# A change to a kernel

A Trainium2 kernel in raw Bass. Each change is traced through the code before it is run; then its result is given, and at the end why.

## The inputs

From the reference program:

~~~python
kernel_name = 'mk_adaln_ffn_d2_seqx_r4_6b55d6'
~~~

The reference program's inputs, by name, type and shape:

~~~text
x: float32 [16, 256, 512]
cond_2048: float32 [16, 512]
L0_cond_rms_weight: float32 [512]
L0_cond_Wk: float32 [512, 512]
L0_cond_Wo: float32 [512, 512]
L0_cond_ln_gamma: float32 [512]
L0_cond_ln_beta: float32 [512]
L0_ffn_w1: float32 [2048, 512]
L0_ffn_w2: float32 [2048, 512]
L0_ffn_w3: float32 [512, 2048]
L1_ffn_Wr: float32 [512, 8]
L1_ffn_We: float32 [8, 512, 512]
L1_ffn_be: float32 [8, 512]
~~~

## The kernel

This version passes the check below. Parts that the changes do not touch are left out, as marked.

~~~python
from contextlib import ExitStack
import concourse.bass as bass
from concourse import mybir
F32 = mybir.dt.float32
F32R = mybir.dt.float32r
# ... lines 6 to 11 stand in the diff
P = 128
QD = 32
NQ = P // QD
QMAX = 127.0
CLIP = 1e-5
RMS_EPS = 1e-6
def adaln_ffn_moe(nc, x, cond, taps, rms_w, WkT, WoT, gamma, beta, w1T, w2T, w3T, Wr, We, be, out):
    B, S, D = x.shape
    FF = w1T.shape[1]
    E = We.shape[0]
    K = taps.shape[1]
    TOK = B * S
    NT = TOK // P
    TB = S // P
    BLK = 8
    NBLK = B * BLK
    KD = D // P
    KF = FF // P
    CH = 512
    NC = FF // CH
    NI = D // NQ
    GI = 16
    NG = NI // GI
# ... lines 35 to 40 stand in the diff
        def sem(name):
            return ctx.enter_context(nc.semaphore(name))
        def dram(name, shape):
            return nc.dram_tensor(name, shape, F32, kind="Internal").ap()
        proj_d = dram("proj_scratch", (B, D))
# ... lines 46 to 51 stand in the diff
            n = 4 if dt in (F32, F32R) else 2
            size = n
            for s in shape[1:]:
                size *= s
            assert at >= 0 and at + size // 4 <= words, (name, at, size, words)
            return nc.alloc_sbuf_tensor_at(name, list(shape), dt, offset=base + 4 * at)
        a_x, a_w12, a_w3, a_T = 0, NT * D, NT * D + KD * FF, NT * D + KD * FF + KF * D // 2
        a_h = a_T + NI * WIN
        X = place("X", a_x, [P, NT, D])
        XP = place("XP", a_x, [P, NBLK, NI])
        W12 = place("W12", a_w12, [P, KD, 2 * FF], BF16)
# ... lines 63 to 73 left out
        a_s = a_h + 4 * FF
# ... lines 75 to 93 left out
        IDF = place("IDF", a, [P, P])
        IDB = place("IDB", a + P, [P, P], BF16)
        sm = place("sm", a + P + P // 2, [P, 96])
        R = place("R", a_w3, [P, D])
# ... lines 98 to 107 left out
        AMX = place("AMX", a_w3 + 7 * D + 3 * P + B, [P, B])
        ATT = place("ATT", a_w3 + 7 * D + 3 * P + 2 * B, [P, KD * B])
        DOT, KSS, KRS, SCO, ATC = (sm[:, 64 + i:65 + i] for i in range(5))
        GMX, GSM = sm[0:1, 70:70 + B], EROW[:, 2 * P:2 * P + B]
# ... lines 112 to 114 left out
        HMS, HR, HM, HO, HI, HQ, OD, RSTD = (col(8 + i) for i in range(8))
        MV = [sm[:, 32 + 2 * t:34 + 2 * t] for t in range(2)]
        BS = [sm[:, 36 + 6 * t:42 + 6 * t] for t in range(2)]
        WSUM, WMEAN, WSC = ([sm[:, 48 + 3 * i + w:49 + 3 * i + w] for w in range(3)] for i in range(3))
# ... lines 119 to 151 stand in the diff
        TR = [bank[4].bitcast(BF16), bank[5].bitcast(BF16)]
        DN = bank[6]
        TY = bank[7].bitcast(BF16)
        x_in = [sem(f"x_in{i}") for i in range(8)]
        att_in, wo_in, norm_in, taps_in, taps_out = sem("att_in"), sem("wo_in"), sem("norm_in"), sem("taps_in"), sem("taps_out")
        w_in = [[sem(f"w_in{w}_{c}") for c in range(4)] for w in range(3)]
        T_in, proj_out = sem("T_in"), sem("proj_out")
        pj_in = [sem(f"pj_in{t}") for t in range(2)]
        x1_out = [sem(f"x1_out{t}") for t in range(2)]
        xp_in, z_out = sem("xp_in"), sem("z_out")
        const = sem("const")
        repr_sum, repr_ev, repr_T, repr_Tev, keys_done = sem("repr_sum"), sem("repr_ev"), sem("repr_T"), sem("repr_Tev"), sem("keys_done")
        rwq_done, kss_done, dot_done, krs_done = sem("rwq_done"), sem("kss_done"), sem("dot_done"), sem("krs_done")
        sco_done, row_done, soft_v, soft_e, colT_done = sem("sco_done"), sem("row_done"), sem("soft_v"), sem("soft_e"), sem("colT_done")
        att_v, att_pe, att_copy, proj_pe, proj_ev = sem("att_v"), sem("att_pe"), sem("att_copy"), sem("proj_pe"), sem("proj_ev")
        att_pool = sem("att_pool")
        w_abs, w_tot, w_step, w_round, w_tern = (sem(n) for n in ("w_abs", "w_tot", "w_step", "w_round", "w_tern"))
        sum_done, stats_done, mv_done, gam_done, y_done, ymax_done = (sem(n) for n in ("sum_done", "stats_done", "mv_done", "gam_done", "y_done", "ymax_done"))
        ysq_done, rstd_done, yo_done, yi_done, yq_done = (sem(n) for n in ("ysq_done", "rstd_done", "yo_done", "yi_done", "yq_done"))
        yint_done, yqt_done, tr1_done, qyt_done = (sem(n) for n in ("yint_done", "yqt_done", "tr1_done", "qyt_done"))
        pool_a = sem("pool_a")
        g_done, u_done, silu_done, hm_done = (sem(n) for n in ("g_done", "u_done", "silu_done", "hm_done"))
        hsq_done, hmax_done, ho_done, hi_done, hq_done = (sem(n) for n in ("hsq_done", "hmax_done", "ho_done", "hi_done", "hq_done"))
        pool_h = sem("pool_h")
        hint_done, qh_done, tr2_done, qt_done, down_done, x1_done = (sem(n) for n in ("hint_done", "qh_done", "tr2_done", "qt_done", "down_done", "x1_done"))
# ... lines 177 to 189 stand in the diff
                slot(n, n % TB, n == 0, False)
            with eng.Fori(2, B - 1) as b:
                for t in range(TB):
                    slot(b * TB + t, t, False, False)
            for t in range(TB):
# ... lines 195 to 201 stand in the diff
            sp.dma_start(QB[:], bass.AP(cond.tensor, D, [[0, P], [1, D]])).then_inc(att_in, 16)
            for i in range(8):
                w = NT // 8
                sp.dma_start(X[:, w * i:w * i + w, :], x.rearrange("b (u p) d -> p (b u) d", p=P)[:, w * i:w * i + w, :]) \
                    .then_inc(x_in[i], 16)
            sp.dma_start(GAM[:], bass.AP(gamma.tensor, 0, [[0, P], [1, D]])).then_inc(norm_in, 16)
            sp.dma_start(BET[:], bass.AP(beta.tensor, 0, [[0, P], [1, D]])).then_inc(norm_in, 16)
            sp.wait_ge(const, 8)
            sp.dma_start(TZ[:, :, WIN - K:WIN], taps.rearrange("(k p) u -> p k u", p=P)).then_inc(taps_in, 16)
# ... lines 211 to 218 left out
            sp.dma_start(proj_d, PROJ[0:B, :]).then_inc(proj_out, 16)
            sp.wait_ge(proj_out, 16)
            def load_pj(n, t):
# ... lines 222 to 224 left out
                sp.dma_start(PJ[t][:], bass.AP(proj_d.tensor, b * D, [[0, P], [1, D]])).then_inc(pj_in[t], 16)
            def store_x1(n, t):
                sp.wait_ge(x1_done, n + 1)
                sp.dma_start(x1_d[bass.ds(n * P, P), :], X1[t][:]).then_inc(x1_out[t], 16)
            def load_xp(b):
                for t in range(TB):
                    sp.wait_ge(x1_out[t], 16 * b + 16)
                for j in range(NQ):
                    src = bass.AP(x1_d.tensor, b * S * D + j * NI, [[D, QD], [QD * D, BLK], [1, NI]])
                    sp.dma_start(XP[QD * j:QD * j + QD, bass.ds(b * BLK, BLK), :], src).then_inc(xp_in, 16)
# ... lines 235 to 238 left out
            for j in range(NQ):
                src = bass.AP(taps_d.tensor, j * NI * PADW, [[1, QD], [PADW, NI], [1, WIN]])
                sp.dma_start(T[QD * j:QD * j + QD, :, :], src).then_inc(T_in, 16)
# ... lines 242 to 245 left out
            with sp.Fori(1, B - 1) as b:
# ... lines 247 to 250 left out
                store_x1(b * TB, 0)
            store_x1(NT - 3, 1)
            load_xp(B - 2)
            store_x1(NT - 2, 0)
# ... lines 255 to 295 stand in the diff
            pool.memset(SELW[:], 1.0).then_inc(const, 1)
            pool.memset(MHALF, -0.5).then_inc(const, 1)
            pool.memset(TZ[:], 0.0).then_inc(const, 1)
            pool.wait_ge(const, 4)
            pool.affine_select(out=IDF[:], in_=ONES[:], compare_op=ALU.is_equal, fill=0.0, base=0,
                               pattern=[[-1, P]], channel_multiplier=1).then_inc(const, 1)
            pool.affine_select(out=SELW[:], in_=SELW[:], compare_op=ALU.is_ge, fill=0.0, base=QD * (P - NQ),
                               pattern=[[-QD, 2 * P - NQ]], channel_multiplier=1).then_inc(const, 1)
            pool.affine_select(out=MSK[:], in_=ONES[:, 0:B], compare_op=ALU.is_ge, fill=0.0, base=0,
                               pattern=[[-BLK, B]], channel_multiplier=1).then_inc(const, 1)
            pool.wait_ge(const, 7)
            pool.affine_select(out=SELW[:], in_=SELW[:], compare_op=ALU.is_ge, fill=0.0, base=QD - 1 - QD * (P - NQ),
                               pattern=[[QD, 2 * P - NQ]], channel_multiplier=-1)
            pool.affine_select(out=MSK[:], in_=MSK[:], compare_op=ALU.is_ge, fill=0.0, base=BLK - 1,
                               pattern=[[BLK, B]], channel_multiplier=-1)
            pool.tensor_copy(IDB[:], IDF[:]).then_inc(const, 1)
            pool.wait_ge(kss_done, 1)
            pool.tensor_scalar(KRS, KSS, 1.0 / D, RMS_EPS, ALU.mult, ALU.add).then_inc(att_pool, 1)
            pool.wait_ge(att_pool, 1)
            pool.tensor_tensor(KRS, KRS, MHALF, ALU.pow).then_inc(krs_done, 1)
            def reg(value):
                return value if isinstance(value, int) else pool.to_reg(value)
            def rstd(n, t):
# ... lines 319 to 321 left out
                pool.tensor_scalar(RSTD[t], MV[t][:, 1:2], 1.0, RMS_EPS, ALU.mult, ALU.add).then_inc(pool_a, 1)
                pool.wait_ge(pool_a, 7 * n + 1)
                pool.tensor_tensor(RSTD[t], RSTD[t], MHALF, ALU.pow).then_inc(rstd_done, 1)
            def y_scales(n, t):
# ... lines 326 to 330 left out
                pool.tensor_scalar(YR[t], YMS[t], 1.0 / D, RMS_EPS, ALU.mult, ALU.add).then_inc(pool_a, 1)
# ... lines 332 to 351 left out
            def h_scales(n, t):
# ... lines 353 to 360 left out
                pool.tensor_scalar(HR[t], HMS[t], OU[t], OU[t], ALU.mult, ALU.mult).then_inc(pool_h, 1)
                pool.wait_ge(const, 8)
                pool.wait_ge(pool_h, step2)
                pool.tensor_scalar(HR[t], HR[t], 1.0 / FF, RMS_EPS, ALU.mult, ALU.add).then_inc(pool_h, 1)
# ... lines 365 to 367 left out
                pool.tensor_tensor(HR[t], HR[t], OU[t], ALU.mult).then_inc(pool_h, 1)
                pool.wait_ge(pool_h, 7 * n + 4)
                pool.wait_ge(hmax_done, n + 1)
                pool.tensor_tensor(HO[t], HR[t], HM[t], ALU.mult).then_inc(pool_h, 1)
# ... lines 372 to 376 left out
                pool.tensor_scalar(HO[t], HO[t], 1.0 / QMAX, None, ALU.mult).then_inc(ho_done, 1)
                pool.wait_ge(hi_done, n + 1)
                pool.tensor_tensor(HQ[t], HR[t], HI[t], ALU.mult).then_inc(hq_done, 1)
                if not early(n):
                    pool.wait_ge(x1_done, n - 1)
                pool.tensor_tensor(OD[t], HO[t], WMEAN[2], ALU.mult).then_inc(pool_h, 1)
            rstd(0, 0)
            y_scales(0, 0)
            def slot(n, t, first, last):
                if not last:
                    rstd(n + 1, 1 - t)
                    y_scales(n + 1, 1 - t)
                h_scales(n, t)
            over_tiles(pool, slot)
            pool.wait_ge(x1_done, NT)
            pool.memset(BD[1][:], 0.0).then_inc(bd_zero, 1)
# ... lines 393 to 402 stand in the diff
            for w, (wT, st) in enumerate(((w1T, stage0), (w2T, stage1))):
                for c in range(KD):
                    act.dma_start(st[:, c, :], wT[P * c:P * c + P, :]).then_inc(w_in[w][c], 16)
            act.dma_start(WoS[:], WoT.rearrange("(k p) d -> p k d", p=P)).then_inc(wo_in, 16)
# ... lines 407 to 417 left out
            nc.scalar.copy(RT[:].rearrange("p k m -> p (k m)"), bank[7]).then_inc(repr_Tev, 1)
            act.wait_ge(keys_done, 1)
            nc.scalar.activation(KJ[:], bank[5], ACT.Square, accum_out=KSS).then_inc(kss_done, 1)
# ... lines 421 to 423 left out
            nc.scalar.copy(ATT[:], bank[7][:, 256:256 + KD * B]).then_inc(att_copy, 1)
            act.wait_ge(proj_pe, 1)
            nc.scalar.copy(PROJ[0:B, :], bank[4][0:B, :]).then_inc(proj_ev, 1)
# ... lines 427 to 433 left out
            def evac_tr1(n, t):
                act.wait_ge(tr1_done, n + 1)
                nc.scalar.copy(QyT[t][:].rearrange("p k m -> p (k m)"), TY[:, 0:D]).then_inc(qyt_done, 1)
# ... lines 437 to 449 left out
            def square_h(n, t):
                act.wait_ge(hm_done, NC * (n + 1))
                act.wait_ge(ysq_done, n + 2 if not (isinstance(n, int) and n == NT - 1) else NT)
# ... lines 453 to 455 left out
            def slot(n, t, first, last):
                silu(n, t, 0)
                silu(n, t, 1)
                if not first:
                    evac_tr2(n - 1)
                silu(n, t, 2)
                silu(n, t, 3)
                if not last:
                    square_y(n + 1, 1 - t)
                square_h(n, t)
                if not last:
                    evac_tr1(n + 1, 1 - t)
# ... lines 468 to 476 left out
            act.wait_ge(z_done, 4 * NG)
            def z_copy(n, t):
                if not early(n):
                    act.wait_ge(zt_pe, n - 1)
                nc.scalar.copy(ZC[t][:].rearrange("p q c -> p (q c)"),
                               XP[:, bass.ds(n * NQ, NQ), :].rearrange("p q c -> p (q c)")).then_inc(zc_done, 1)
            for t in range(TB):
                act.wait_ge(x1_out[t], 16 * B)
            z_copy(0, 0)
            z_copy(1, 1)
            with act.Fori(1, B) as b:
                z_copy(b * TB, 0)
# ... lines 489 to 509 stand in the diff
            nc.vector.tensor_tensor(RW[:], RW[:], QB[:], ALU.mult).then_inc(rwq_done, 1)
            def ternary(w):
                dve.wait_ge(w_tot, w + 1)
                if w == 2:
                    dve.wait_ge(ysq_done, 1)
                nc.vector.tensor_reduce(WSUM[w], bank[6][:, 4 * w:4 * w + 4], AX.X, ALU.add).then_inc(w_step, 1)
                dve.wait_ge(w_step, 3 * w + 1)
                nc.vector.tensor_scalar(WMEAN[w], WSUM[w], 1.0 / WCOUNT, CLIP, ALU.mult, ALU.max).then_inc(w_step, 1)
# ... lines 518 to 521 left out
                for c in range(4):
                    if w == 2:
                        dst = W3[:].rearrange("p k d -> p (k d)")[:, FF * c:FF * c + FF]
                    else:
                        dst = W12[:, c, FF * w:FF * w + FF]
                    if w or c:
                        dve.wait_ge(w_tern, 4 * w + c)
                    nc.vector.tensor_scalar(TMP[:], st[:, c, :], WSC[w], 1.0, ALU.mult, ALU.min).then_inc(w_round, 1)
                    dve.wait_ge(w_round, 4 * w + c + 1)
                    nc.vector.tensor_scalar(dst, TMP[:], -1.0, None, ALU.max).then_inc(w_tern, 1)
            ternary(0)
            dve.wait_ge(repr_sum, 1)
            nc.vector.tensor_copy(R[:], bank[5]).then_inc(repr_ev, 1)
# ... lines 535 to 537 left out
            nc.vector.tensor_tensor_reduce(QB[:], bank[5], RW[:], 1.0, 0.0, ALU.mult, ALU.add, DOT).then_inc(dot_done, 1)
            dve.wait_ge(dot_done, 1)
            dve.wait_ge(krs_done, 1)
            nc.vector.tensor_tensor(SCO, DOT, KRS, ALU.mult).then_inc(sco_done, 1)
            dve.wait_ge(row_done, 1)
            row = bank[7][0:1, 0:P].rearrange("o (b k) -> o b k", k=BLK)
            nc.vector.tensor_reduce(GMX, row, AX.X, ALU.max).then_inc(soft_v, 1)
# ... lines 545 to 629 left out
            def slot(n, t, first, last):
                h_mul(n, t, 0)
                if not last:
                    front_1(n + 1, 1 - t)
                h_mul(n, t, 1)
                if not last:
                    front_2(n + 1, 1 - t)
                h_mul(n, t, 2)
                if not last:
                    front_3(n + 1, 1 - t)
                h_mul(n, t, 3)
                if not last:
                    front_4(n + 1, 1 - t)
                h_max(n, t)
                if not last:
                    front_5(n + 1, 1 - t)
                h_quant(n, t)
                if not first:
                    x1_add(n - 1, 1 - t)
# ... lines 649 to 666 left out
            for t in range(TB):
                dve.wait_ge(x1_out[t], 16 * B)
            def z_turned(n, t):
                dve.wait_ge(zt_pe, n + 1)
                if not early(n):
                    dve.wait_ge(lg_done, n - 1)
                nc.vector.tensor_copy(ZT[t][:].rearrange("p j (q u) -> p q j u", q=NQ),
                                      bank[4 + t].rearrange("p (q j u) -> p q j u", q=NQ, j=NQ)).then_inc(zt_done, 1)
# ... lines 675 to 679 left out
            def wide(m):
                return m[:].rearrange("p (n o) -> p n o", o=1).broadcast_to([P, NT, E])
            step = [0]
            def v(i):
                step[0] += 1
                i.then_inc(route_v, 1)
                dve.wait_ge(route_v, step[0])
            dve.wait_ge(lg_done, NT)
            dve.wait_ge(route_p, 1)
            v(nc.vector.tensor_copy(CAND[:], IOE[:].bitcast(I32)))
            v(nc.vector.tensor_scalar(IOE[:], CAND[:], -float(E), None, ALU.add))
            v(nc.vector.tensor_copy(LG[:].rearrange("p n e -> p (n e)"), bank[6][:, 0:NR]))
            v(nc.vector.tensor_reduce(M1[:], LG[:], AX.X, ALU.max))
            v(nc.vector.tensor_tensor(OH1[:], LG[:], wide(M1), ALU.is_equal))
            v(nc.vector.tensor_tensor(CAND[:], OH1[:], IOE[:], ALU.mult))
            v(nc.vector.tensor_reduce(S1[:], CAND[:], AX.X, ALU.min))
            v(nc.vector.tensor_tensor(OH1[:], IOE[:], wide(S1), ALU.is_equal))
            v(nc.vector.scalar_tensor_tensor(out=L2[:], in0=OH1[:], scalar=-3e38, in1=LG[:], op0=ALU.mult, op1=ALU.add))
            v(nc.vector.tensor_reduce(M2[:], L2[:], AX.X, ALU.max))
            v(nc.vector.tensor_tensor(OH2[:], L2[:], wide(M2), ALU.is_equal))
            v(nc.vector.tensor_tensor(CAND[:], OH2[:], IOE[:], ALU.mult))
# ... lines 701 to 754 stand in the diff
            for n in range(NT):
                if n % (NT // 8) == 0:
                    pe.wait_ge(x_in[n // (NT // 8)], 16)
                o = P - NQ - NQ * n
                i = nc.tensor.matmul(bank[5], SELW[:, o:o + P], X[:, n, :], start=(n == 0), stop=(n == NT - 1))
# ... lines 760 to 777 left out
            nc.tensor.matmul(bank[7][0:1, 0:P], SCO, IDF[:], start=True, stop=True).then_inc(row_done, 1)
            pe.wait_ge(soft_v, 5)
            nc.tensor.matmul(bank[7][:, P:P + 1], ROWS[:], ONES[0:1, 0:1], start=True, stop=True).then_inc(colT_done, 1)
# ... lines 781 to 836 left out
            def slot(n, t, first, last):
                up(n, t, 0)
                up(n, t, 1)
                if not first:
                    turn_h(n - 1)
                up(n, t, 2)
                up(n, t, 3)
                if not first:
                    down(n - 1)
                if not last:
                    turn_y(n + 1, 1 - t)
# ... lines 848 to 871 left out
            pe.wait_ge(z_done, 4 * NG)
            pe.wait_ge(route_in, 16)
            def turn_z(n, t):
                pe.wait_ge(zc_done, n + 1)
# ... lines 876 to 880 left out
            def logits(n, t):
# ... lines 882 to 885 left out
                i.then_inc(lg_done, 1)
# ... lines 887 to 891 left out
            with pe.Fori(1, B - 1) as b:
                for t in range(TB):
                    turn_z(b * TB + t + 1, 1 - t)
                    logits(b * TB + t, t)
# ... lines 896 to 932 stand in the diff
    from concourse.bass_utils import run_bass_kernel_spmd
    arrays = {
        "x": inputs["x"],
        "cond": inputs["cond_2048"],
# ... lines 937 to 959 left out
~~~

## The check

Each version is built for the chip and then run in the instruction-level simulator with its race detector on. The run must end, and the outputs must be finite and agree with the reference within bounds. A version can fail by a data race, a semaphore race, a deadlock, NaN or inf, wrong values, a read of memory that it has not written, or a refusal by the build. The simulator fills memory that was never written with NaN and refuses most reads of bytes that still belong to an earlier tile.

## Change 1, to the kernel above

~~~diff
--- before.py
+++ after.py
@@ -6,6 +6,7 @@
 BF16 = mybir.dt.bfloat16
 I16 = mybir.dt.int16
 I32 = mybir.dt.int32
+U32 = mybir.dt.uint32
 ALU = mybir.AluOpType
 ACT = mybir.ActivationFunctionType
 AX = mybir.AxisListType
@@ -35,6 +36,12 @@
     WIN = 2 * QD
     PADW = 3 * QD
     WCOUNT = float(D * FF)
+    NK = 2 * NT
+    MT = NK + E
+    UN = 4
+    NGR = NT // UN
+    CC = NK // 4
+    assert MT % UN == 0
     assert S // BLK == QD and TB == 2 and KD == NQ and NBLK == P and K <= QD and D == CH
     ctx = ExitStack()
     with ctx:
@@ -46,6 +53,7 @@
         taps_d = dram("taps_scratch", (D, PADW))
         x1_d = dram("x1_scratch", (TOK, D))
         z_d = dram("z_scratch", (TOK, D))
+        y_d = dram("y_scratch", (2 * TOK + P, D))
         base = (nc.sbuf_base + 31) // 32 * 32
         words = (nc.sbuf_usable_end - base) // 4
         def place(name, at, shape, dt=F32):
@@ -119,33 +127,62 @@
         MHALF = sm[:, 57:58]
         WPART = place("WPART", a_w3 + 7 * D + 3 * P + 2 * B + KD * B, [P, 12])
         NEXP = KD * D
-        WH = [place(f"WH{e}", 2 * e * NEXP, [P, KD, D], F32R) for e in range(E)]
-        WL = [place(f"WL{e}", (2 * e + 1) * NEXP, [P, KD, D], F32R) for e in range(E)]
-        a = 2 * E * NEXP
-        assert a <= a_T + NI * WIN // 2 and a + 2 * NEXP <= a_h
-        WST = [place(f"WST{i}", a + NEXP * i, [P, KD, D]) for i in range(2)]
-        ZR = [place(f"ZR{i}", a_h + D * i, [P, D]) for i in range(2)]
-        X1C = [place(f"X1C{i}", a_h + D * (2 + i), [P, D]) for i in range(2)]
-        ZH = [place(f"ZH{i}", a_h + D * (4 + i), [P, KD, P], F32R) for i in range(2)]
-        ZL = [place(f"ZL{i}", a_h + D * (6 + i), [P, KD, P], F32R) for i in range(2)]
-        BEV = place("BEV", a_h + 8 * D, [2, E * D])
+        W2 = place("W2", 0, [P, E, 2, KD, D], F32R)
+        def where(e):
+            return (e + E // 2) % E
+        WRAW = [place(f"WRAW{e}", (2 * where(e) + 1) * NEXP, [P, KD, D]) for e in range(E)]
+        a = a_T + NI * WIN // 2
+        assert a == 2 * E * NEXP and CC * P <= UN * D and a + 2 * UN * D <= a_h
+        AOH = [place(f"AOH{i}", a + CC * P // 2 * i, [P, CC, P], BF16) for i in range(2)]
+        ZR = [place(f"ZR{i}", a + UN * D + D * i, [P, D]) for i in range(UN)]
+        YS = [place(f"YS{i}", a_h + D * i, [P, D]) for i in range(UN)]
+        ZH = [place(f"ZH{i}", a_h + D * (UN + i), [P, KD, P], F32R) for i in range(2)]
+        ZL = [place(f"ZL{i}", a_h + D * (UN + 2 + i), [P, KD, P], F32R) for i in range(2)]
+        BEB = place("BEB", a_h + 8 * D, [P, E, D])
+        X1C = place("X1C", 0, [P, NT, D])
+        YC = [[place(f"YC{i}_{k}", NT * D + (2 * i + k) * UN * D, [P, UN, D]) for k in range(2)] for i in range(NGR // 2)]
         a = a_s
         ZC = [place(f"ZC{i}", a + D * i, [P, NQ, NI]) for i in range(2)]
         ZT = [place(f"ZT{i}", a + D * (2 + i), [P, NQ, NI]) for i in range(2)]
-        a += 4 * D
-        BEP = place("BEP", a_s, [2, E * D], F32R)
+        BOH = [place(f"BOH{i}", a + CC * MT * i, [P, CC, 2, MT], BF16) for i in range(2)]
+        a += CC * MT * 2
+        GE = place("GE", a, [1, MT, E])
+        a += MT * E
+        MW = (MT + 7) // 8 * 8
+        TEF, TEK, TSUM, TPAD, TTOK = (place(n, a + MW * i, [1 if i < 2 else P, MT]) for i, n in
+                                      enumerate(("TEF", "TEK", "TSUM", "TPAD", "TTOK")))
+        a += 5 * MW
+        TEXP, TPLC, IDG, IDS = (place(n, a + MW * i, [1 if i < 2 else P, MT], I32) for i, n in
+                                enumerate(("TEXP", "TPLC", "IDG", "IDS")))
+        a += 4 * MW
+        IXG, IXS = ([place(f"{n}{i}", a + 8 * (UN * j + i), [P, 1], I32) for i in range(UN)] for j, n in enumerate(("IXG", "IXS")))
+        assert a + 16 * UN <= a_s + 8 * D
         NR = NT * E
         LG, L2, OH1, OH2, CAND, IOE = (place(n, a_s + 8 * D + NR * i, [P, NT, E]) for i, n in
                                        enumerate(("LG", "L2", "OH1", "OH2", "CAND", "IOE")))
+        SA, SB = LG, L2
         a = a_s + 8 * D + 6 * NR
-        GATE = place("GATE", a, [P, NR])
-        a += NR
         M1, M2, S1, S2, EX, P1, P2 = (place(n, a + NT * i, [P, NT]) for i, n in
                                       enumerate(("M1", "M2", "S1", "S2", "EX", "P1", "P2")))
-        WRS = place("WRS", a + 7 * NT, [P, KD, E])
-        BMK = place("BMK", a + 7 * NT + KD * E, [2, 2])
-        ONF = place("ONF", a + 7 * NT + KD * E + 8, [2, P])
-        ONR = place("ONR", a + 7 * NT + KD * E + 8 + P, [2, P], F32R)
+        a += 7 * NT
+        WRS = place("WRS", a, [P, KD, E])
+        a += KD * E
+        CNT = place("CNT", a, [P, NT, E], BF16)
+        TRI, ONB, IOSB = (place(n, a + NR // 2 + P // 2 * i, [P, P], BF16) for i, n in enumerate(("TRI", "ONB", "IOSB")))
+        a += NR // 2 + 3 * P // 2
+        IOS = place("IOS", a, [P, P], I32)
+        IOSF = place("IOSF", a + P, [P, P])
+        a += 2 * P
+        TEI = place("TEI", a, [P, E], I32)
+        TE, ENDA, ENDB, STA = (place(n, a + E * (1 + i), [P, E]) for i, n in enumerate(("TE", "ENDA", "ENDB", "STA")))
+        PIDI = place("PIDI", a + 5 * E, [P, 2], I32)
+        PIDX = place("PIDX", a + 6 * E, [P, 2])
+        a += 7 * E
+        POS, MTF = (place(n, a + NK * i, [P, NK]) for i, n in enumerate(("POS", "MTF")))
+        MTI = place("MTI", a + 2 * NK, [P, NK], I32)
+        SLB, MTB = (place(n, a + 3 * NK + NK // 2 * i, [P, NK], BF16) for i, n in enumerate(("SLB", "MTB")))
+        a += 4 * NK
+        assert a <= a_s + 8 * D + 5 * (D // 2) + 2 * D + FF // 2 + KD * PADW
         PS = ctx.enter_context(nc.psum_tensor("PS", [P, 8, CH], F32))
         bank = [PS[:, i, :] for i in range(8)]
         GP, UP = [bank[0], bank[2]], [bank[1], bank[3]]
@@ -177,13 +214,17 @@
         bd_zero, bd_done, conv_done, z_done = sem("bd_zero"), sem("bd_done"), sem("conv_done"), sem("z_done")
         zc_done, zt_pe, zt_done, lg_done = sem("zc_done"), sem("zt_pe"), sem("zt_done"), sem("lg_done")
         route_in, route_v, route_e = sem("route_in"), sem("route_v"), sem("route_e")
-        route_p = sem("route_p")
-        we_in = [sem(f"we_in{i}") for i in range(2)]
-        wh_done, wl_done, be_in, be_done, gate_done = sem("wh_done"), sem("wl_done"), sem("be_in"), sem("be_done"), sem("gate_done")
-        zr_in = [sem(f"zr_in{t}") for t in range(2)]
-        x1c_in = [sem(f"x1c_in{t}") for t in range(2)]
-        out_done = [sem(f"out_done{t}") for t in range(2)]
-        trz_done, zh_done, zl_done, exp_done, mix_done = (sem(n) for n in ("trz_done", "zh_done", "zl_done", "exp_done", "mix_done"))
+        route_p, cnt_done, pre_done = sem("route_p"), sem("cnt_done"), sem("pre_done")
+        oh_done, tab_done, slots_done = sem("oh_done"), sem("tab_done"), sem("slots_done")
+        we_in = [sem(f"we_in{e}") for e in range(E // 2)]
+        wh_done, wl_pool, wl_dve, be_in = sem("wh_done"), sem("wl_pool"), sem("wl_dve"), sem("be_in")
+        ix_done = sem("ix_done")
+        zr_in = [sem(f"zr_in{i}") for i in range(UN)]
+        y_out = [sem(f"y_out{i}") for i in range(UN)]
+        trz_done, zh_done, zl_done, exp_done, ys_done = (sem(n) for n in ("trz_done", "zh_done", "zl_done", "exp_done", "ys_done"))
+        x1c_in, yc_in = ([sem(f"{n}{i}") for i in range(NGR // 2)] for n in ("x1c_in", "yc_in"))
+        out_done = sem("out_done")
+        mix_a, mix_done = sem("mix_a"), sem("mix_done")
         block = ctx.enter_context(nc.Block())
         def over_tiles(eng, slot):
             for n in range(2 * TB):
@@ -195,7 +236,15 @@
                 slot(NT - TB + t, t, False, t == TB - 1)
         def early(n):
             return isinstance(n, int) and n < 2
-        EORD = [4, 5, 6, 7, 0, 1, 2, 3]
+        def over_slots(eng, slot):
+            for m in range(UN):
+                slot(m, m, True, False)
+            with eng.Fori(1, MT // UN - 1) as g:
+                for i in range(UN):
+                    slot(g * UN + i, i, False, False)
+            for m in range(MT - UN, MT):
+                slot(m, m % UN, False, True)
+        EP = 5
         @block.sync
         def _(sp):
             sp.dma_start(RW[:], bass.AP(rms_w.tensor, 0, [[0, P], [1, D]])).then_inc(att_in, 16)
@@ -255,41 +304,40 @@
             store_x1(NT - 1, 1)
             load_xp(B - 1)
             sp.dma_start(WRS[:], Wr.rearrange("(k p) e -> p k e", p=P)).then_inc(route_in, 16)
+            def load_expert(e):
+                sp.dma_start(WRAW[e][:], We[e].rearrange("(k p) f -> p k f", p=P)).then_inc(we_in[e % (E // 2)], 16)
+            sp.wait_ge(u_done, NC * NT)
+            load_expert(0)
+            load_expert(1)
+            sp.wait_ge(down_done, NT)
+            load_expert(2)
+            sp.wait_ge(bd_done, NG)
+            load_expert(3)
             sp.wait_ge(z_done, 4 * NG)
             with sp.Fori(0, B) as b:
                 for j in range(NQ):
                     dst = bass.AP(z_d.tensor, b * S * D + j * NI, [[D, QD], [QD * D, BLK], [1, NI]])
                     sp.dma_start(dst, XP[QD * j:QD * j + QD, bass.ds(b * BLK, BLK), :]).then_inc(z_out, 16)
-            sp.dma_start(BEV[:], bass.AP(be.tensor, 0, [[0, 2], [1, E * D]])).then_inc(be_in, 16)
-            for i, e in enumerate(EORD):
-                if i >= 2:
-                    sp.wait_ge(wl_done, i - 1)
-                sp.dma_start(WST[i % 2][:], We[e].rearrange("(k p) f -> p k f", p=P)).then_inc(we_in[i % 2], 16)
+            sp.dma_start(BEB[:].rearrange("p e d -> p (e d)"), bass.AP(be.tensor, 0, [[0, P], [1, E * D]])).then_inc(be_in, 16)
+            sp.wait_ge(zc_done, NT)
             sp.wait_ge(z_out, 16 * NQ * B)
-            def load_z(n, t):
-                if not early(n):
-                    sp.wait_ge(trz_done, n - 1)
-                sp.dma_start(ZR[t][:], z_d[bass.ds(n * P, P), :]).then_inc(zr_in[t], 16)
-            def load_x1(n, t):
-                if not early(n):
-                    sp.wait_ge(out_done[t], 16 * (n // 2) if isinstance(n, int) else 8 * (n - t))
-                sp.dma_start(X1C[t][:], x1_d[bass.ds(n * P, P), :]).then_inc(x1c_in[t], 16)
-            def store_out(n, t):
-                sp.wait_ge(mix_done, E * n + E)
-                dst = out.rearrange("b s d -> (b s) d")[bass.ds(n * P, P), :]
-                sp.dma_start(dst, X1C[t][:]).then_inc(out_done[t], 16)
-            for t in range(TB):
-                load_z(t, t)
-                load_x1(t, t)
-            with sp.Fori(0, B - 1) as b:
-                for t in range(TB):
-                    load_z(b * TB + t + 2, t)
-                    store_out(b * TB + t, t)
-                    load_x1(b * TB + t + 2, t)
-            for t in range(TB):
-                store_out(NT - TB + t, t)
-            for t in range(TB):
-                sp.wait_ge(out_done[t], 16 * B)
+            sp.wait_ge(wh_done, E // 2)
+            for e in range(E // 2, E):
+                load_expert(e)
+            sp.wait_ge(ys_done, MT)
+            def rows(t, first, g):
+                return t[bass.ds(first + g * UN * P, UN * P), :].rearrange("(u p) d -> p u d", p=P)
+            for g in range(NGR // 2):
+                sp.dma_start(X1C[:, UN * g:UN * g + UN, :], rows(x1_d, 0, g)).then_inc(x1c_in[g], 16)
+            for i in range(UN):
+                sp.wait_ge(y_out[i], 16 * (MT // UN))
+            for g in range(NGR):
+                if g >= NGR // 2:
+                    sp.wait_ge(mix_done, UN * (g - NGR // 2 + 1))
+                for k in range(2):
+                    sp.dma_start(YC[g % (NGR // 2)][k][:], rows(y_d, k * TOK, g)).then_inc(yc_in[g % (NGR // 2)], 16)
+                if g >= NGR // 2:
+                    sp.dma_start(X1C[:, UN * g:UN * g + UN, :], rows(x1_d, 0, g)).then_inc(x1c_in[g % (NGR // 2)], 16)
         @block.gpsimd
         def _(pool):
             pool.memset(ONES[:], 1.0).then_inc(const, 1)
@@ -393,10 +441,49 @@
             for t in range(TB):
                 pool.wait_ge(x1_out[t], 16 * B)
             pool.iota(IOE[:].bitcast(I32), pattern=[[0, NT], [1, E]], base=0, channel_multiplier=0).then_inc(route_p, 1)
-            pool.memset(ONF[:], 1.0).then_inc(route_p, 1)
-            pool.wait_ge(route_p, 2)
-            pool.affine_select(out=BMK[:], in_=ONF[:, 0:2], compare_op=ALU.is_equal, fill=0.0, base=0,
-                               pattern=[[-1, 2]], channel_multiplier=1).then_inc(route_p, 1)
+            pool.iota(IOS[:], pattern=[[1, P]], base=0, channel_multiplier=0).then_inc(route_p, 1)
+            pool.iota(PIDI[:], pattern=[[2 * TOK + P, 2]], base=0, channel_multiplier=1).then_inc(route_p, 1)
+            pool.memset(ONB[:], 1.0).then_inc(route_p, 1)
+            pool.wait_ge(route_p, 4)
+            pool.affine_select(out=TRI[:], in_=ONB[:], compare_op=ALU.is_gt, fill=0.0, base=0,
+                               pattern=[[1, P]], channel_multiplier=-1).then_inc(route_p, 1)
+            for e in range(EP):
+                pool.wait_ge(wh_done, e + 1)
+                pool.tensor_tensor(W2[:, where(e), 1], WRAW[e][:], W2[:, where(e), 0].bitcast(F32), ALU.subtract).then_inc(wl_pool, 1)
+            pool.wait_ge(z_out, 16 * NQ * B)
+            def gather(m, i, n_ix):
+                used, ready = reg(m - UN + 1) if not (isinstance(m, int) and m < UN) else None, reg(n_ix + 1)
+                pool.wait_ge(slots_done, 1)
+                if used is not None:
+                    pool.wait_ge(trz_done, used)
+                pool.tensor_copy(IXG[i][:], IDG[:, bass.ds(m, 1)]).then_inc(ix_done, 1)
+                pool.wait_ge(slots_done, 1)
+                pool.wait_ge(ix_done, ready)
+                pool.indirect_dma_start(ZR[i][:], None, z_d, bass.IndirectOffsetOnAxis(IXG[i][:].bitcast(U32), 0)) \
+                    .then_inc(zr_in[i], 16)
+            def scatter(m, i, n_ix):
+                before = m // UN if isinstance(m, int) else None
+                sent = None if before == 0 else reg(16 * before if before is not None else 4 * (m - i))
+                done, ready = reg(m + 1), reg(n_ix + 1)
+                pool.wait_ge(slots_done, 1)
+                if sent is not None:
+                    pool.wait_ge(y_out[i], sent)
+                pool.tensor_copy(IXS[i][:], IDS[:, bass.ds(m, 1)]).then_inc(ix_done, 1)
+                pool.wait_ge(slots_done, 1)
+                pool.wait_ge(ix_done, ready)
+                pool.wait_ge(ys_done, done)
+                pool.indirect_dma_start(y_d, bass.IndirectOffsetOnAxis(IXS[i][:].bitcast(U32), 0), YS[i][:], None) \
+                    .then_inc(y_out[i], 16)
+            for m in range(UN - 1):
+                gather(m, m, m)
+            def slot(m, i, first, last):
+                ahead = UN - 1
+                if not last or m + ahead < MT:
+                    gather(m + ahead, (i + ahead) % UN, 2 * m + ahead)
+                    scatter(m, i, 2 * m + ahead + 1)
+                else:
+                    scatter(m, i, MT + m)
+            over_slots(pool, slot)
         @block.scalar
         def _(act):
             act.dma_start(WkS[:], WkT.rearrange("(k p) d -> p k d", p=P)).then_inc(att_in, 16)
@@ -489,21 +576,23 @@
                 z_copy(b * TB + 1, 1)
             act.wait_ge(route_v, 15)
             nc.scalar.activation(EX[:], M2[:], ACT.Exp).then_inc(route_e, 1)
-            for i, e in enumerate(EORD):
-                act.wait_ge(we_in[i % 2], 16 * (i // 2 + 1))
-                if e == EORD[4]:
+            for e in range(E):
+                act.wait_ge(we_in[e % (E // 2)], 16 * (2 * e // E + 1))
+                if e == 4:
                     act.wait_ge(z_out, 16 * NQ * B)
-                nc.scalar.copy(WH[e][:], WST[i % 2][:]).then_inc(wh_done, 1)
-            def z_high(n, t):
-                act.wait_ge(trz_done, n + 1)
-                if not early(n):
-                    act.wait_ge(exp_done, E * (n - 1))
+                nc.scalar.copy(W2[:, where(e), 0], WRAW[e][:]).then_inc(wh_done, 1)
+            def slot(m, i, first, last):
+                t = i % 2
+                act.wait_ge(trz_done, m + 1)
+                if not (first and m < 2):
+                    act.wait_ge(exp_done, m - 1)
                 nc.scalar.copy(ZH[t][:].rearrange("p k m -> p (k m)"), bank[4 + t]).then_inc(zh_done, 1)
-            z_high(0, 0)
-            z_high(1, 1)
-            with act.Fori(1, B) as b:
-                z_high(b * TB, 0)
-                z_high(b * TB + 1, 1)
+            over_slots(act, slot)
+            for g in range(NGR):
+                act.wait_ge(mix_done, UN * (g + 1))
+                dst = out.rearrange("b s d -> (b s) d")[UN * P * g:UN * P * g + UN * P, :].rearrange("(u p) d -> p u d", p=P)
+                act.dma_start(dst, X1C[:, UN * g:UN * g + UN, :]).then_inc(out_done, 16)
+            act.wait_ge(out_done, 16 * NGR)
         @block.vector
         def _(dve):
             dve.wait_ge(att_in, 48)
@@ -701,54 +790,110 @@
             v(nc.vector.tensor_reduce(S2[:], CAND[:], AX.X, ALU.min))
             v(nc.vector.tensor_tensor(OH2[:], IOE[:], wide(S2), ALU.is_equal))
             v(nc.vector.tensor_tensor(M2[:], M2[:], M1[:], ALU.subtract))
+            nc.vector.tensor_tensor(CNT[:], OH1[:], OH2[:], ALU.add).then_inc(cnt_done, 1)
+            dve.wait_ge(route_p, 5)
+            v(nc.vector.tensor_copy(IOSF[:], IOS[:]))
+            v(nc.vector.tensor_copy(IOSB[:], IOSF[:]))
+            v(nc.vector.tensor_copy(PIDX[:], PIDI[:]))
             dve.wait_ge(route_e, 1)
             v(nc.vector.tensor_scalar(P1[:], EX[:], 1.0, None, ALU.add))
             v(nc.vector.reciprocal(P1[:], P1[:]))
             v(nc.vector.tensor_tensor(P2[:], P1[:], EX[:], ALU.mult))
-            v(nc.vector.tensor_tensor(OH1[:], OH1[:], wide(P1), ALU.mult))
-            v(nc.vector.tensor_tensor(OH2[:], OH2[:], wide(P2), ALU.mult))
-            v(nc.vector.tensor_tensor(GATE[:], OH1[:].rearrange("p n e -> p (n e)"), OH2[:].rearrange("p n e -> p (n e)"), ALU.add))
-            dve.wait_ge(be_in, 16)
-            dve.wait_ge(route_p, 3)
-            nc.vector.tensor_copy(ONR[:], ONF[:]).then_inc(be_done, 1)
-            nc.vector.tensor_copy(BEP[:], BEV[:]).then_inc(be_done, 1)
-            dve.wait_ge(be_done, 2)
-            nc.vector.tensor_tensor(BEV[:], BEV[:], BEP[:].bitcast(F32), ALU.subtract).then_inc(be_done, 1)
-            dve.wait_ge(be_done, 3)
-            nc.vector.tensor_scalar(BEV[:], BEV[:], BMK[:, 1:2], None, ALU.mult).then_inc(be_done, 1)
-            dve.wait_ge(be_done, 4)
-            nc.vector.scalar_tensor_tensor(out=BEP[:], in0=BEP[:].bitcast(F32), scalar=BMK[:, 0:1], in1=BEV[:],
-                                           op0=ALU.mult, op1=ALU.add).then_inc(be_done, 1)
-            for i, e in enumerate(EORD):
-                dve.wait_ge(wh_done, i + 1)
-                nc.vector.tensor_tensor(WL[e][:], WST[i % 2][:], WH[e][:].bitcast(F32), ALU.subtract).then_inc(wl_done, 1)
-            def z_low(n, t):
-                dve.wait_ge(zh_done, n + 1)
-                if not early(n):
-                    dve.wait_ge(exp_done, E * (n - 1))
+            dve.wait_ge(pre_done, 2)
+            PRE, TOT = (bank[i][:, 0:NR].rearrange("p (n e) -> p n e", e=E) for i in (4, 5))
+            v(nc.vector.tensor_copy(SA[:], TOT))
+            src, dst, d = SA, SB, 1
+            while d < NT:
+                nc.vector.tensor_copy(dst[:, 0:d, :], src[:, 0:d, :])
+                v(nc.vector.tensor_tensor(dst[:, d:NT, :], src[:, d:NT, :], src[:, 0:NT - d, :], ALU.add))
+                src, dst, d = dst, src, 2 * d
+            upto = src
+            v(nc.vector.tensor_scalar(TEI[:], upto[:, NT - 1, :], 1.0 / P, 0.5 - 0.5 / P, ALU.mult, ALU.add))
+            v(nc.vector.tensor_copy(TE[:], TEI[:]))
+            v(nc.vector.tensor_copy(ENDA[:], TEI[:]))
+            src, dst, d = ENDA, ENDB, 1
+            while d < E:
+                nc.vector.tensor_copy(dst[:, 0:d], src[:, 0:d])
+                v(nc.vector.tensor_tensor(dst[:, d:E], src[:, d:E], src[:, 0:E - d], ALU.add))
+                src, dst, d = dst, src, 2 * d
+            END = src
+            v(nc.vector.tensor_tensor(STA[:], END[:], TE[:], ALU.subtract))
+            v(nc.vector.tensor_tensor(upto[:], upto[:], TOT, ALU.subtract))
+            v(nc.vector.tensor_tensor(upto[:], upto[:], PRE, ALU.add))
+            v(nc.vector.scalar_tensor_tensor(out=upto[:], in0=STA[:].rearrange("p (o e) -> p o e", o=1).broadcast_to([P, NT, E]),
+                                             scalar=float(P), in1=upto[:], op0=ALU.mult, op1=ALU.add))
+            for k, oh in enumerate((OH1, OH2)):
+                v(nc.vector.tensor_tensor(CAND[:], oh[:], upto[:], ALU.mult))
+                v(nc.vector.tensor_reduce(POS[:, NT * k:NT * k + NT], CAND[:], AX.X, ALU.add))
+            v(nc.vector.tensor_scalar(MTI[:], POS[:], 1.0 / P, 0.5 / P - 0.5, ALU.mult, ALU.add))
+            v(nc.vector.tensor_copy(MTF[:], MTI[:]))
+            nc.vector.tensor_copy(MTB[:], MTI[:])
+            v(nc.vector.scalar_tensor_tensor(out=SLB[:], in0=MTF[:], scalar=-float(P), in1=POS[:], op0=ALU.mult, op1=ALU.add))
+            for q in range(NK // CC):
+                h = q % 2
+                cols = slice(CC * q, CC * q + CC)
+                if q >= 2:
+                    dve.wait_ge(tab_done, q - 1)
+                def along(t, n):
+                    return t[:, cols].rearrange("p (c o) -> p c o", o=1).broadcast_to([P, CC, n])
+                def over(t, first, n):
+                    return t[:, first:first + n].rearrange("p (o n) -> p o n", o=1).broadcast_to([P, CC, n])
+                v(nc.vector.tensor_tensor(BOH[h][:, :, 0, :], over(IOSB, 0, MT), along(MTB, MT), ALU.is_equal))
+                nc.vector.tensor_tensor(AOH[h][:], over(IOSB, 0, P), along(SLB, P), ALU.is_equal).then_inc(oh_done, 1)
+                v(nc.vector.tensor_scalar(BOH[h][:, :, 1, :], BOH[h][:, :, 0, :], PIDX[:, 0:1], None, ALU.mult))
+                number = IOSB[:, CC * q + 1:CC * q + CC + 1].rearrange("p (c o) -> p c o", o=1).broadcast_to([P, CC, MT])
+                nc.vector.tensor_tensor(BOH[h][:, :, 0, :], BOH[h][:, :, 0, :], number, ALU.mult).then_inc(oh_done, 1)
+            v(nc.vector.tensor_tensor(GE[:], IOSF[0:1, 0:MT].rearrange("p (m o) -> p m o", o=1).broadcast_to([1, MT, E]),
+                                      END[0:1, :].rearrange("p (o e) -> p o e", o=1).broadcast_to([1, MT, E]), ALU.is_ge))
+            v(nc.vector.tensor_reduce(TEF[:], GE[:], AX.X, ALU.add))
+            v(nc.vector.tensor_scalar(TEF[:], TEF[:], float(E - 1), None, ALU.min))
+            v(nc.vector.tensor_copy(TEXP[:], TEF[:]))
+            v(nc.vector.tensor_scalar(TEK[:], TEF[:], E / 2 - 0.5, -float(E), ALU.is_ge, ALU.mult))
+            v(nc.vector.scalar_tensor_tensor(out=TPLC[:], in0=TEF[:], scalar=E / 2, in1=TEK[:], op0=ALU.add, op1=ALU.add))
+            dve.wait_ge(tab_done, NK // CC)
+            NUM, PART = bank[7][:, 0:MT], bank[7][:, MT:2 * MT]
+            v(nc.vector.tensor_copy(TSUM[:], PART))
+            v(nc.vector.scalar_tensor_tensor(out=TSUM[:], in0=NUM, scalar=float(P), in1=TSUM[:], op0=ALU.mult, op1=ALU.add))
+            v(nc.vector.tensor_scalar(TPAD[:], NUM, 0.5, PIDX[:, 1:2], ALU.is_lt, ALU.mult))
+            v(nc.vector.scalar_tensor_tensor(out=IDS[:], in0=TSUM[:], scalar=-float(P), in1=TPAD[:], op0=ALU.add, op1=ALU.add))
+            v(nc.vector.tensor_scalar(TTOK[:], NUM, NT + 0.5, -float(TOK), ALU.is_ge, ALU.mult))
+            v(nc.vector.tensor_tensor(TTOK[:], TTOK[:], TSUM[:], ALU.add))
+            nc.vector.tensor_scalar(IDG[:], TTOK[:], -float(P), 0.0, ALU.add, ALU.max).then_inc(slots_done, 1)
+            for e in range(EP, E):
+                dve.wait_ge(wh_done, e + 1)
+                nc.vector.tensor_tensor(W2[:, where(e), 1], WRAW[e][:], W2[:, where(e), 0].bitcast(F32), ALU.subtract).then_inc(wl_dve, 1)
+            def z_low(m, t, early):
+                dve.wait_ge(zh_done, m + 1)
+                if not early:
+                    dve.wait_ge(exp_done, m - 1)
                 nc.vector.tensor_tensor(ZL[t][:].rearrange("p k m -> p (k m)"), bank[4 + t],
                                         ZH[t][:].rearrange("p k m -> p (k m)").bitcast(F32), ALU.subtract).then_inc(zl_done, 1)
-            def mix(n, t):
-                for e in range(E):
-                    dve.wait_ge(exp_done, E * n + e + 1)
-                    if e == 0:
-                        dve.wait_ge(x1c_in[t], 16 * (n // 2 + 1) if isinstance(n, int) else 8 * (n - t) + 16)
-                    else:
-                        dve.wait_ge(mix_done, E * n + e)
-                    nc.vector.scalar_tensor_tensor(out=X1C[t][:], in0=bank[e % 4], scalar=GATE[:, bass.ds(n * E + e, 1)],
-                                                   in1=X1C[t][:], op0=ALU.mult, op1=ALU.add).then_inc(mix_done, 1)
-            z_low(0, 0)
-            z_low(1, 1)
-            mix(0, 0)
-            z_low(2, 0)
-            mix(1, 1)
-            with dve.Fori(1, B - 1) as b:
-                for t in range(TB):
-                    z_low(b * TB + t + 1, 1 - t)
-                    mix(b * TB + t, t)
-            z_low(NT - 1, 1)
-            mix(NT - 2, 0)
-            mix(NT - 1, 1)
+            dve.wait_ge(be_in, 16)
+            z_low(0, 0, True)
+            def slot(m, i, first, last):
+                if not last or m + 1 < MT:
+                    z_low(m + 1, (i + 1) % 2, first and m + 1 < 2)
+                e = dve.value_load(TEXP[0:1, bass.ds(m, 1)], min_val=0, max_val=E - 1)
+                dve.wait_ge(exp_done, m + 1)
+                if not first:
+                    dve.wait_ge(y_out[i], 16 * (m // UN) if isinstance(m, int) else 4 * (m - i))
+                nc.vector.tensor_tensor(YS[i][:], bank[i], BEB[:, bass.ds(e, 1), :].rearrange("p o d -> p (o d)"),
+                                        ALU.add).then_inc(ys_done, 1)
+            over_slots(dve, slot)
+            for g in range(NGR):
+                yc = YC[g % (NGR // 2)]
+                half = g // (NGR // 2)
+                dve.wait_ge(x1c_in[g % (NGR // 2)], 16 * (half + 1))
+                dve.wait_ge(yc_in[g % (NGR // 2)], 32 * (half + 1))
+                for u in range(UN):
+                    n = UN * g + u
+                    nc.vector.scalar_tensor_tensor(out=X1C[:, n, :], in0=yc[0][:, u, :], scalar=P1[:, n:n + 1], in1=X1C[:, n, :],
+                                                   op0=ALU.mult, op1=ALU.add).then_inc(mix_a, 1)
+                for u in range(UN):
+                    n = UN * g + u
+                    dve.wait_ge(mix_a, n + 1)
+                    nc.vector.scalar_tensor_tensor(out=X1C[:, n, :], in0=yc[1][:, u, :], scalar=P2[:, n:n + 1], in1=X1C[:, n, :],
+                                                   op0=ALU.mult, op1=ALU.add).then_inc(mix_done, 1)
         @block.tensor
         def _(pe):
             pe.wait_ge(const, 8)
@@ -896,37 +1041,42 @@
             turn_z(NT - 1, 1)
             logits(NT - 2, 0)
             logits(NT - 1, 1)
-            def turn_r(n, t):
-                pe.wait_ge(zr_in[t], 16 * (n // 2 + 1) if isinstance(n, int) else 8 * (n - t) + 16)
-                if not early(n):
-                    pe.wait_ge(zl_done, n - 1)
+            pe.wait_ge(cnt_done, 1)
+            pe.wait_ge(route_p, 5)
+            cnt = CNT[:].rearrange("p n e -> p (n e)")
+            nc.tensor.matmul(bank[4][:, 0:NR], TRI[:], cnt, start=True, stop=True).then_inc(pre_done, 1)
+            nc.tensor.matmul(bank[5][:, 0:NR], ONB[:], cnt, start=True, stop=True).then_inc(pre_done, 1)
+            for q in range(NK // CC):
+                pe.wait_ge(oh_done, 2 * q + 2)
+                for c in range(CC):
+                    i = nc.tensor.matmul(bank[7][:, 0:2 * MT], AOH[q % 2][:, c, :], BOH[q % 2][:, c, :, :].rearrange("p v m -> p (v m)"),
+                                         start=(q == 0 and c == 0), stop=(q == NK // CC - 1 and c == CC - 1))
+                i.then_inc(tab_done, 1)
+            def turn_r(m, i, early):
+                t = i % 2
+                pe.wait_ge(zr_in[i], 16 * (m // UN + 1) if isinstance(m, int) else 4 * (m - i) + 16)
+                if not early:
+                    pe.wait_ge(zl_done, m - 1)
                 for k in range(KD):
-                    i = nc.tensor.transpose(bank[4 + t][:, P * k:P * k + P], ZR[t][:, P * k:P * k + P], IDF[:])
-                i.then_inc(trz_done, 1)
-            def experts(n, t):
-                pe.wait_ge(zl_done, n + 1)
-                for e in range(E):
-                    if not (isinstance(n, int) and n == 0 and e < 4):
-                        pe.wait_ge(mix_done, E * n + e - 3)
-                    for k in range(KD):
-                        for m, (zz, ww) in enumerate(((ZH, WH), (ZH, WL), (ZL, WH))):
-                            nc.tensor.matmul(bank[e % 4], zz[t][:, k, :], ww[e][:, k, :], start=(k == 0 and m == 0), stop=False)
-                    nc.tensor.matmul(bank[e % 4], ONR[:], BEP[:, D * e:D * e + D], start=False, stop=True).then_inc(exp_done, 1)
-            pe.wait_ge(lg_done, NT)
-            turn_r(0, 0)
-            pe.wait_ge(be_done, 5)
-            pe.wait_ge(wl_done, E)
-            turn_r(1, 1)
-            experts(0, 0)
-            turn_r(2, 0)
-            experts(1, 1)
-            with pe.Fori(1, B - 1) as b:
-                for t in range(TB):
-                    turn_r(b * TB + t + 1, 1 - t)
-                    experts(b * TB + t, t)
-            turn_r(NT - 1, 1)
-            experts(NT - 2, 0)
-            experts(NT - 1, 1)
+                    x = nc.tensor.transpose(bank[4 + t][:, P * k:P * k + P], ZR[i][:, P * k:P * k + P], IDF[:])
+                x.then_inc(trz_done, 1)
+            pe.wait_ge(slots_done, 1)
+            turn_r(0, 0, True)
+            pe.wait_ge(wl_pool, EP)
+            pe.wait_ge(wl_dve, E - EP)
+            def slot(m, i, first, last):
+                if not last or m + 1 < MT:
+                    turn_r(m + 1, (i + 1) % UN, first and m + 1 < 2)
+                q = pe.value_load(TPLC[0:1, bass.ds(m, 1)], min_val=0, max_val=E - 1)
+                pe.wait_ge(zl_done, m + 1)
+                if not first:
+                    pe.wait_ge(ys_done, m - UN + 1)
+                for k in range(KD):
+                    for n, (zz, part) in enumerate(((ZH, 0), (ZH, 1), (ZL, 0))):
+                        x = nc.tensor.matmul(bank[i], zz[i % 2][:, k, :], W2[:, bass.ds(q, 1), part, k, :].rearrange("p o d -> p (o d)"),
+                                             start=(k == 0 and n == 0), stop=(k == KD - 1 and n == 2))
+                x.then_inc(exp_done, 1)
+            over_slots(pe, slot)
 def kernel(**inputs):
     import numpy as np
     import concourse.bacc as bacc
~~~

### Trace

1. Hunks in order.
- `U32`; constants `NK`, `MT`, `UN`, `NGR`, `CC`; DRAM `y_d` of `2*TOK+P` rows.
- Placement: `W2`/`WRAW` replace `WH`/`WL`/`WST`; new `AOH`, `BOH`, `YS`, `BEB`, `YC`, index tables; `WRS` moves.
- Semaphores: `cnt_done`, `pre_done`, `oh_done`, `tab_done`, `slots_done`, `ix_done`, `y_out`, `ys_done`, `yc_in`; helper `over_slots`.
- SP: early expert loads, `BEB`, final loads of `X1C` and `YC`.
- Pool: iotas, `TRI`, low halves of experts 0 to 4, indirect gather and scatter.
- ACT: high halves, `ZH`, output stores.
- DVE: slot tables, `ZL`, bias add into `YS`, final mix.
- PE: banks 4, 5, 7 for tables, transposes, expert matmuls into banks 0 to 3.

2. Numbers. D=512, B=16, NT=32, TOK=4096, FF=2048, E=8, NK=64, MT=72, NGR=8, CC=16. In words: a_w12=16384, a_w3=24576, a_T=28672, a_h=36864, a_s=45056. `2*E*NEXP`=32768=a_T+4096, and 32768+4096=a_h, so the first assert holds. The tables at a_s end at 3592 ≤ 4096. The routing area ends at 2680 ≤ 3712. `BEB` ends exactly at a_s.

3. Early expert loads. `WRAW[0]` lies at 18432 and `WRAW[1]` at 22528, inside `W12`, behind `sp.wait_ge(u_done, NC * NT)`. `WRAW[2]` at 26624 falls in the a_w3 area, behind `down_done`. `WRAW[3]` at 30720 falls in the a_T area, behind `bd_done`. The placement of `BD` and `T` is left out. Experts 4 to 7 land on `XP` after `zc_done` NT and `z_out`. Can 16 on `we_in[0]` come from expert 4? `sp.wait_ge(wh_done, E // 2)` holds that load until ACT has passed its wait.

4. Low halves. Pool waits `wh_done` e+1 for e=0..4, DVE for e=5..7; PE waits `wl_pool` 5 and `wl_dve` 3 before reading `W2`. Both parts are written under the name `W2`. On a float32r output from Pool, and on a register-offset moving operand `W2[:, bass.ds(q, 1), ...]`, the Trainium skill does not say; these two stay open.

5. Routing counts. Twelve printed `v` calls plus three give `route_v` 15 at the `M2` subtract, which matches ACT's wait. `TRI[p, j]` is 1 for p<j, so bank 4 holds the exclusive prefix. DVE's last earlier reads of banks 4 and 5 (`z_turned`) lead to `lg_done` NT, then `cnt_done`. Each DVE instruction takes one PSUM tensor input. `BOH` overlays `ZC`/`ZT`, free once `lg_done` reaches NT. `tab_done` q-1 guards reuse for q=2,3.

6. Arithmetic, with round-to-nearest conversion. `TEI`: count 0 gives 0.496→0, 1 gives 0.504→1, 128 gives 1.496→1. `MTI`: position 0 gives -0.496→0, 127 gives 0.496→0, 128 gives 0.504→1. The bf16 values stay at or below 127 and are exact. For a filled slot `NUM`=c+1, so `IDS`=128c+p, the row k·4096+128n+p. For an empty slot `TSUM`=0 and `TPAD`=p+8320, so `IDS`=8192+p, inside the 8320 rows. `IDG` clamps empty slots to row 0. `TPLC` equals `where(e)`. The values agree with the intent.

7. `ix_done`. The prologue leaves 3. Slot 0: gather ready 4, scatter ready 5. Slot 30 starts at 63, ready 64 and 65. Slot 68 still gathers 71. Slot 69 starts at 141=MT+69; slot 71 waits 144=72+72. Every wait names the copy just issued.

8. Pipeline waits. `gather(m)` waits `trz_done` m-3, which frees `ZR[i]` and `IXG[i]`. `turn_r(m+1)` at i=3 waits 4(4g+4)+16=16g+32, the (g+2)-th load of ring 0. `zl_done` m-1 frees bank 4+t, `exp_done` m-1 frees `ZH`/`ZL`, `ys_done` m-3 frees bank i, and `y_out[i]` 16g frees `YS[i]`. Is there a cycle? Scatter m needs PE slot m, which needs gather m+1, issued two pool slots earlier, and `z_low(m)` from DVE slot m-1. Every dependency points backwards.

9. Scatter destinations. The write is `pool.indirect_dma_start(y_d, ...IXS[i]..., YS[i][:], None).then_inc(y_out[i], 16)`. Filled rows are unique, and inside one DMA the pad rows 8192+p are unique too. Across DMAs every empty slot on partition p targets the same row 8192+p. What orders two scatters? `pool.wait_ge(y_out[i], sent)` covers scatter m-4. The path through `ys_done` m+1 also passes `y_out[i]` of m-4, and neither shows scatter m-2 or m-1 complete. Scatters m-2 to m can be in flight together.

Do two such tiles carry pads? The 8192 entries fill at most 71 tiles, since the padding is at most 8·127 < 1024. Tile 71 is therefore empty and writes all rows 8192 to 8319. With 70 tiles or fewer used, tile 70 is empty as well. With 71 used, the padding is 896 over eight experts of at most 127 each, so each expert has at least 7 pad slots, and tile 70 is the last tile of an expert. Scatter 71 waits `y_out[3]` ≥ 272 (scatter 67); scatter 70 increments `y_out[2]`, which nothing waits on until SP's final wait. The Trainium skill, "DMA: Bandwidth & Descriptors", states that the same engine or queue does not order two DMAs and that only the completion semaphore does. Two unordered writes hit the same DRAM rows for any input.

10. Tail. `X1C` and `YC` overlay `W2` (0 to 32768) after `ys_done` 72, which follows `exp_done` 72. `y_d` is read after `y_out[i]` 288, and only rows below 8192, all written. For g=4, `mix_done` 4 frees `YC[0]` and shows that DVE has passed the waits 16 and 32 before the second loads. ACT stores after `mix_done` 4(g+1) and waits 128. The removed `out_done[t]` waits are replaced by this one.

11. Weighing. Counts, bounds and values close. The two operand forms of step 4 could be refused by the build, which would come first, but no printed line shows a refusal. The write-write overlap of step 9 is certain on every input, though it touches rows that are never read, so it shows only through the race detector. The forecast is a data race on the pad rows of `y_d` between neighbouring scatters.

Verdict before the run: it fails with a data race (chance of passing: 36 in 100).

### Result

The version failed with a data race.

~~~text
RaceCondition: Single-core race (core 0)
WRITE(y_scratch) without proper synchronization with prior op WRITE(y_scratch) that updates y_out0 to 288, but this WRITE only waited on y_out0 >= 272. Both are SDMA packets (numbered per (queue, engine) ring, over the whole run, in the order their producers registered them): prior is packet #140 on SWDGE queue 0 (qPoolDynamic) engine 0; current is packet #141 on SWDGE queue 0 (qPoolDynamic) engine 0: same ring (engine 0), but no packet from #140 up to (not including) #141 carries DMB or WB, and a bit on the later packet itself orders nothing before it. Remedy: DMB or WB on the earlier packet  [cut]
Prior Instruction I-1197 :  PL DMACopy out=[dt.float32@y_scratch_set:[[512, 8320], [1, 512]]] in=[dt.float32@YS0_117_set:[[512, 128], [1, 512]], dt.uint32@IXS0_155_set:[[1, 128], [1, 1]], R[Pool_last_index_1195]] queue=qPoolDynamic mode=Copy oob_is_err=True cce_op=AluOpType.bypass single_packet=False ant_dge_precooked=False  update:S[y_out0]+=16
Current Instruction I-1206 :  PL DMACopy out=[dt.float32@y_scratch_set:[[512, 8320], [1, 512]]] in=[dt.float32@YS1_118_set:[[512, 128], [1, 512]], dt.uint32@IXS1_156_set:[[1, 128], [1, 1]], R[Pool_last_index_1204]] queue=qPoolDynamic mode=Copy oob_is_err=True cce_op=AluOpType.bypass single_packet=False ant_dge_precooked=False  update:S[y_out1]+=16
~~~

## Trying a fix

Step 9 found it: the prior write, from `YS0` and raising `y_out0` to 288, is scatter 68; the current one, from `YS1`, is scatter 69, behind only 272. Both hit rows 8192+p. Per-tile pad rows remove the overlap without serialising scatters. The message is cut.

~~~diff
--- before.py
+++ after.py
@@ -54,5 +54,5 @@
         x1_d = dram("x1_scratch", (TOK, D))
         z_d = dram("z_scratch", (TOK, D))
-        y_d = dram("y_scratch", (2 * TOK + P, D))
+        y_d = dram("y_scratch", (2 * TOK + MT * P, D))
         base = (nc.sbuf_base + 31) // 32 * 32
         words = (nc.sbuf_usable_end - base) // 4
@@ -855,5 +855,6 @@
             v(nc.vector.tensor_copy(TSUM[:], PART))
             v(nc.vector.scalar_tensor_tensor(out=TSUM[:], in0=NUM, scalar=float(P), in1=TSUM[:], op0=ALU.mult, op1=ALU.add))
-            v(nc.vector.tensor_scalar(TPAD[:], NUM, 0.5, PIDX[:, 1:2], ALU.is_lt, ALU.mult))
+            v(nc.vector.tensor_scalar(TPAD[:], IOSF[:, 0:MT], float(P), PIDX[:, 1:2], ALU.mult, ALU.add))
+            v(nc.vector.scalar_tensor_tensor(out=TPAD[:], in0=NUM, scalar=0.5, in1=TPAD[:], op0=ALU.is_lt, op1=ALU.mult))
             v(nc.vector.scalar_tensor_tensor(out=IDS[:], in0=TSUM[:], scalar=-float(P), in1=TPAD[:], op0=ALU.add, op1=ALU.add))
             v(nc.vector.tensor_scalar(TTOK[:], NUM, NT + 0.5, -float(TOK), ALU.is_ge, ALU.mult))
~~~

An empty slot of tile m now goes to row 8192+128m+p, so no two scatters share a row. The largest is 17407, inside 17408 rows and exact in fp32. `IDG` does not use `TPAD`, and the extra `v` call only raises `route_v` beyond ACT's wait for 15. Each new instruction takes at most one PSUM tensor. The remaining risk is the tail, the loads of `X1C` and `YC` and the final mix, which the first race may have hidden. A pass is likely. Chance of passing: 82 in 100.

The patched version passed the check.

The run confirms that separate pad rows remove the reported race, and that the loads of `X1C` and `YC` and the final mix pass behind it; the patched version was not run on a chip. The patch removes the shared rows and adds no wait between scatters, so neighbouring scatters can still be in flight together. It gives up 9088 further rows of `y_d` and one extra Vector instruction.

## Why change 1 failed

The deciding rule is in the message and in the Trainium skill, "DMA: Bandwidth & Descriptors": a shared queue or engine does not order two DMAs' writes, and the completion semaphore does. Before the change each `store_out` wrote its own rows of `out`, with no shared rows for empty slots.

By the code only the checker objects: `rows(y_d, k * TOK, g)` reads rows below 8192, never the pad rows (not run on a chip).

The trace in hindsight. Step 9 decided it, and its conclusion holds. It proved the overlap for scatters 70 and 71; the message reports an earlier pair inside the same window, which depends on the routing counts.

The result settles step 4: the build accepted the float32r output from Pool and the `bass.ds(q, 1)` operand, and the patched version keeps both. That says nothing about the chip.

Steps 3 and 5 rested on left-out lines (placement of `BD` and `T`, the body of `logits`). Step 2 inferred FF and E, and step 6 assumed round-to-nearest conversion. The trace named no second fault, and the patched version's run showed none.

To carry over. When a change adds pipelined indirect scatters with a dump area for empty slots, compute the destination rows of the empty slots per DMA. Check that any two DMAs that write the same row are ordered, for instance by a wait, direct or through another engine, on the earlier one's completion semaphore; the check asks for an order even where the row is never read.
